# A change to a kernel

A Trainium2 kernel in raw Bass. Each change is traced through the code before it is run; then its result is given, and at the end why.

## The inputs

The reference program's inputs, by name, type and shape:

~~~text
L0_attn_x: float32 [4, 1024, 256]
L0_attn_miu_x: float32 [1, 1, 256]
L0_attn_lam: float32 [5, 1, 1, 256]
L0_attn_A: float32 [256, 160]
L0_attn_Bp: float32 [5, 32, 256]
L0_attn_td_miu: float32 [1, 1, 256]
L0_attn_tdA: float32 [256, 64]
L0_attn_tdB: float32 [64, 256]
L0_attn_u: float32 [4, 64]
L0_attn_Wk: float32 [256, 256]
L0_attn_Wv: float32 [256, 256]
L0_attn_Wr: float32 [256, 256]
L0_attn_Wo: float32 [256, 256]
L0_attn_Wg1: float32 [256, 160]
L0_attn_Wg2: float32 [160, 256]
L0_attn_gamma: float32 [256]
L0_attn_beta: float32 [256]
L0_ffn_Wr: float32 [256, 8]
L0_ffn_br: float32 [8]
L0_ffn_W1: float32 [8, 256, 512]
L0_ffn_b1: float32 [8, 512]
L0_ffn_W2: float32 [8, 512, 256]
L0_ffn_b2: float32 [8, 256]
~~~

## The kernel

This version passes the check below. Parts that the changes do not touch are left out, as marked.

~~~python
from contextlib import ExitStack
import numpy as np
import concourse.bass as bass
from concourse import mybir
F32 = mybir.dt.float32
F32R = mybir.dt.float32r
I32 = mybir.dt.int32
U32 = mybir.dt.uint32
ALU = mybir.AluOpType
ACT = mybir.ActivationFunctionType
AX = mybir.AxisListType
P = 128
NB, T, C = 4, 1024, 256
TOK = NB * T
CC = C // P
HEAD = 64
H2 = P // HEAD
NT = TOK // P
NCH = T // P
HID, E = 512, 8
HC = HID // P
LORA, NS = 32, 5
# ... lines 23 to 29 left out
UB = NB // 2
UN = UB * P
# ... lines 32 to 51 stand in the diff
NLEV = len(LEVELS)
NPAIR = NLEV + 1
LSTEP = 512 // (CC * UB)
NGROW = 7
NJ = 2 * NB
TC5 = NS * P
CSN, CRN = 64, 64
def seq(u, c):
    return 2 * c + u
# ... lines 61 to 67 stand in the diff
            return ctx.enter_context(nc.sbuf_tensor(name, shape, dt))
        xnT = sb("xnT", [P, CC, NB, T + 1])
        w1 = sb("w1", [P, E * CC * HID])
        w2 = sb("w2", [P, E * HC * C])
        b1c = sb("b1c", [P, E * HC])
        bst = sb("bst", [P, NS, C], F32R)
# ... lines 74 to 80 left out
        con = sb("con", [P, NCONST])
        msk = sb("msk", [P, len(LEVELS), LEAF], U32)
        brr = sb("brr", [P, E])
        S = sb("S", [P, 2, UB * CC, P])
# ... lines 85 to 91 left out
        spare = sb("spare", [P, FT])
        of_row = sb("of_row", [P, FT, 2])
# ... lines 94 to 96 left out
        cd = sb("cd", [P, 2, NS, UN])
        mix = sb("mix", [P, 3, CC, UB, P])
        ba = sb("ba", [P, CC, UB, P])
# ... lines 100 to 102 left out
        V = sb("V", [P, 2, UB, C])
        tg = sb("tg", [P, 2, UN + UB * QT])
        tw = sb("tw", [UB * TDR, P])
        AT = sb("AT", [P, 2, H2, CC, UB, P])
        AP_ = sb("AP_", [P, H2, CC, UB, LEAF])
        Ku = sb("Ku", [P, CC, UB, P])
        sq = sb("sq", [P, UB, C])
        yn = sb("yn", [P, UB, C])
        z = sb("z", [P, UB, C])
        Kt, zT = yn, sq
        res = sb("res", [P, 2, UB, C])
        xs = sb("xs", [P, 2, C])
        xsT = sb("xsT", [P, CC, P])
        w1s = sb("w1s", [P, CC, HC, P])
# ... lines 117 to 122 stand in the diff
        F2 = ctx.enter_context(nc.psum_tensor("F2", [P, 1024], F32))
        YB = ctx.enter_context(nc.psum_tensor("YB", [P, 1024], F32))
        G = [G2[:, 0:512], G2[:, 512:1024]]
        FA, FB = F2[:, 0:512], F2[:, 512:1024]
        LL = ctx.enter_context(nc.psum_tensor("LL", [P, 1024], F32))
        L = [LL[:, 0:512], LL[:, 512:1024]]
# ... lines 129 to 132 left out
        cdh_d = nc.dram_tensor("cdh_d", [LORA, CODES], F32, kind="Internal").ap()
# ... lines 134 to 146 left out
        def flat(a):
            return a.rearrange("p b n -> p (b n)")
# ... lines 149 to 155 left out
        aT = AT[:, 0].rearrange("p h c b n -> p (h c b n)")
        aT1 = AT[:, 1].rearrange("p h c b n -> p (h c b n)")
        rout = aT1[:, 0:NROUTE]
        xall = w1[:, 0:NT * C].rearrange("p (n c) -> p n c", n=NT)
# ... lines 160 to 168 stand in the diff
        braw = mix[:, :, :, :, :].rearrange("p s c b n -> p (s c b n)")[:, 0:NS * C].rearrange("p (s n) -> p s n", s=NS)
        mhalf = small[:, 59:60]
# ... lines 171 to 181 left out
        def pair_of(j):
            return G if j % 2 == 0 else [FA, FB]
        def kept(d, j, t):
            return d[:, TC5 * (4 * j + t):TC5 * (4 * j + t + 1)]
# ... lines 186 to 200 stand in the diff
            at = 0 if B == 1 else sum(COLS // b for b in (1, 2, 4, 8, 16, 32, 64) if b < B)
# ... lines 202 to 210 stand in the diff
            eng.wait_ge(s["h"], NJ)
            eng.wait_ge(s["hi"], NJ)
            eng.wait_ge(s["lo"], NJ)
            eng.wait_ge(s["ls"], 1)
        def tensor_program(pe):
            def ln_transpose(j):
# ... lines 217 to 220 left out
                elif j > 1:
                    pe.wait_ge(s["sc"], j - 1)
                for cc in range(CC):
                    for t in range(4):
                        i1 = pe.transpose(pair_of(j)[cc][:, P * t:P * (t + 1)], xtok[:, 4 * j + t, cc * P:(cc + 1) * P], ident)
                i1.then_inc(s["tr"])
            def ln_logits(j):
                pe.wait_ge(s["tc"], j + 1)
                if j == 0:
                    pe.wait_ge(s["c1"], 48)
                for t in range(4):
                    n = 4 * j + t
                    for cc in range(CC):
                        i1 = pe.matmul(L[0][:, n * E:(n + 1) * E], xrow(j, 1)[:, cc, t * P:(t + 1) * P], wrt[:, cc, :], start=(cc == 0), stop=(cc == 1))
                i1.then_inc(s["lg"])
            def ln_codes(j):
                pe.wait_ge(s["xx"], j + 1)
                if j:
                    pe.wait_ge(s["h"], j)
                for g in range(NS):
                    for cc in range(CC):
                        for t in range(4):
                            i1 = pe.matmul(YB[LORA * t:LORA * (t + 1), g * P:(g + 1) * P], wA[:, cc, LORA * g:LORA * (g + 1)],
                                           xxb[j % 2][:, cc, t * P:(t + 1) * P], start=(cc == 0), stop=(cc == 1), tile_position=(0, LORA * t))
                i1.then_inc(s["hm"])
# ... lines 246 to 265 stand in the diff
                elif n == 3:
                    pe.wait_ge(s["d"], q + 1)
                else:
                    pe.wait_ge(s["m"], nth(u, c, 3))
# ... lines 270 to 273 left out
            def decay_down(u, c):
                q = seq(u, c)
                pe.wait_ge(s["x"], nth(u, c, 0))
                pe.wait_ge(s["m"], nth(u, c, 0))
# ... lines 278 to 283 left out
            def decay_up(u, c):
# ... lines 285 to 298 left out
            def key(u, c):
                q = seq(u, c)
                pe.wait_ge(s["x"], nth(u, c, 1))
                pe.wait_ge(s["d"], q + 1)
                project(u, c, "k", wk, 1).then_inc(s["km"])
# ... lines 304 to 317 left out
            def gate_down(u, c):
# ... lines 319 to 329 left out
            def level(u, c, li):
# ... lines 331 to 354 left out
            def block(u, c):
# ... lines 356 to 374 left out
            def read_out(u, c, b):
                q = seq(u, c)
                if b == 0:
                    if c == NCH - 1:
                        pe.wait_ge(s["gr"], NGROW * (q + 1))
                    pe.wait_ge(s["spread"], q + 1)
                    pe.wait_ge(s["v"], q + 1)
                    if q > 1:
# ... lines 383 to 388 stand in the diff
                    for h in range(H2):
                        i1 = pe.matmul(Y[:, at + HEAD * h:at + HEAD * (h + 1)], AT[:, u, h, cc, b, :],
                                       V[:, u, b, cc * P + h * HEAD:cc * P + (h + 1) * HEAD], start=False, stop=(h == H2 - 1))
# ... lines 392 to 431 left out
            def tokens(f):
# ... lines 433 to 440 stand in the diff
                    i1 = pe.transpose(FA[:, cc * P:(cc + 1) * P], xs[:, f % 2, cc * P:(cc + 1) * P], ident)
                i1.then_inc(s["fxt"])
                number[f] = pe.value_load(expert[0:1, f:f + 1], min_val=0, max_val=E - 1)
            def hidden(f):
                pe.wait_ge(s["fx"], f + 1)
                if f:
                    pe.wait_ge(s["fy"], f)
                pe.wait_ge(s["fw"], f + 1)
                for k in range(HC):
                    for cc in range(CC):
                        i1 = pe.matmul(FB[:, k * P:(k + 1) * P], w1s[:, cc, k, :], xsT[:, cc, :], start=(cc == 0), stop=(cc == 1))
                i1.then_inc(s["fhm"])
            def down(f):
                pe.wait_ge(s["fh"], f + 1)
                if f == 0:
                    pe.wait_ge(s["ew2"], 128)
                for k in range(HC):
                    i1 = pe.matmul(FB[:, 0:C], hsT[:, k, :], w2[:, bass.ds(number[f] * (HC * C) + k * C, C)], start=(k == 0), stop=(k == HC - 1))
                i1.then_inc(s["fym"])
            def half(h):
                u, c = h % 2, h // 2
                fa, fb, fc = tiles_of(h)
# ... lines 463 to 474 left out
                if fa is not None:
                    down(fa)
                decay_up(u, c + 1)
                level(*v, 1)
# ... lines 479 to 546 stand in the diff
            level(1, c, 0)
            tokens(LAST[0])
            level(1, c, 1)
# ... lines 550 to 576 left out
        def vector_program(dve):
# ... lines 578 to 604 left out
            def low_codes(j):
                dve.wait_ge(s["hi"], j + 1)
                if j > 1:
                    dve.wait_ge(s[f"cl{j % 2}"], CSN * (j // 2))
                dve.tensor_tensor(codes_l[j % 2].bitcast(F32R), codes_f[j % 2], codes_h[j % 2], ALU.subtract).then_inc(s["lo"])
# ... lines 610 to 614 left out
            def weights():
                dve.wait_ge(s["c2"], 80)
                dve.tensor_copy(bst[:, :, :], braw).then_inc(s["step"])
                dve.wait_ge(s["step"], 1)
                at = slice(2 * LORA, 4 * LORA)
                dve.tensor_tensor(bst[at, :, :], braw[at, :, :], bst[at, :, :].bitcast(F32), ALU.subtract).then_inc(s["bst"])
            def centred():
# ... lines 622 to 624 left out
                dve.tensor_reduce(mwv, wv3, AX.X, ALU.add).then_inc(s["step"])
                dve.wait_ge(s["step"], 2)
                dve.tensor_scalar(mwv, mwv, 1.0 / HEAD, None, ALU.mult).then_inc(s["step"])
                dve.wait_ge(s["step"], 3)
                dve.tensor_tensor(wv3, wv3, bcast(mwv, HEAD), ALU.subtract).then_inc(s["wvc"])
            def area(n):
                return flat(res[:, n // 2, :, :])[:, 256 * (n % 2):256 * (n % 2) + 256].rearrange("p (t e) -> p t e", e=E)
            ex, oh, pre, tot = (area(n) for n in range(4))
            Lg = lgs.rearrange("p (t e) -> p t e", e=E)
            m1 = small[:, 0:NT]
            tl, en = small[:, 32:40], small[:, 40:48]
            rank8 = rout[:, RANK8:RANK8 + NT * E].rearrange("p (t e) -> p t e", e=E)
# ... lines 637 to 646 stand in the diff
                dve.wait_ge(s["step"], 7)
                dve.tensor_tensor(ex, ex, bcast(m1, E), ALU.mult).then_inc(s["ve"])
                dve.wait_ge(s["ve"], NJ + 1)
                dve.tensor_reduce(prob[:, :], ex, AX.X, ALU.max).then_inc(s["ve"])
                dve.wait_ge(s["ve"], NJ + 2)
                dve.tensor_tensor(oh, ex, bcast(prob[:, :], E), ALU.is_equal).then_inc(s["ve"])
                dve.wait_ge(s["ve"], NJ + 3)
                dve.wait_ge(s["c2"], 80)
                dve.tensor_tensor(oh, oh, rank8, ALU.mult).then_inc(s["ve"])
                dve.wait_ge(s["ve"], NJ + 4)
                dve.tensor_reduce(m1, oh, AX.X, ALU.max).then_inc(s["ve"])
# ... lines 658 to 666 stand in the diff
            def tiles_of_experts():
                cnt = ex[:, NT - 1, :]
# ... lines 669 to 683 left out
            def places_of_tiles():
# ... lines 685 to 692 left out
                dve.scalar_tensor_tensor(entry[:, :], placef[:, 1, :], float(FT), placef[:, 0, :], ALU.mult, ALU.add).then_inc(s["ent"])
# ... lines 694 to 700 stand in the diff
                tno = rout[0:1, TILE_NO:TILE_NO + FT * (E - 1)].rearrange("p (j e) -> p j e", e=E - 1)
                w2c = flat(res[0:1, 1, :, :])[:, 0:FT * (E - 1)].rearrange("p (j e) -> p j e", e=E - 1)
                ef = small[0:1, 0:FT]
                dve.wait_ge(s["slot"], 1)
# ... lines 705 to 725 stand in the diff
                else:
                    dve.wait_ge(s["km"], q + 1)
                bk = bank(u, c, f"m{n}")
# ... lines 729 to 735 stand in the diff
                buf = mixture(u, c, n)
                dve.tensor_tensor(buf, buf, xunit(u, c, 1), ALU.add).then_inc(s["x"])
            def key(u, c):
                q = seq(u, c)
                dve.wait_ge(s["km"], q + 1)
                dve.wait_ge(s["d"], q + 1)
                if q > 1:
                    dve.wait_ge(s["kT"], q - 1)
                dve.scalar_tensor_tensor(flat4(K[:, u]), D[:, u, 0:COLS], 1.0, bank(u, c, "k")[:, :], ALU.min, ALU.mult).then_inc(s["k"])
            def level(u, c, li):
# ... lines 746 to 778 left out
            def levels(u, c, *of):
                for li in of:
                    level(u, c, li)
                    if li:
                        grow(u, c, LEVELS[li], li - 1)
# ... lines 784 to 826 left out
            def expert_out(f):
                dve.wait_ge(s["fym"], f + 1)
                dve.wait_ge(s["bp"], f + 1)
                if f > 1:
                    dve.wait_ge(s[f"ys{f % 2}"], 16 * (f // 2))
                dve.scalar_tensor_tensor(ys[:, f % 2, :], FB[:, 0:C], of_row[:, f, 1:2], b2t[:, f % 2, :], ALU.mult, ALU.add).then_inc(s["fy"])
            def half(h):
                u, c = h % 2, h // 2
                fa, fb, fc = tiles_of(h)
# ... lines 836 to 840 left out
                levels(*v, 0)
                mixed(u, c + 1, 2)
                if fa is not None:
# ... lines 844 to 851 stand in the diff
                add_state(u, c)
                mixed(u, c + 1, 3)
                added(u, c + 1, 3)
                variance(u, c)
                levels(*v, 3)
# ... lines 857 to 870 stand in the diff
            moments(0)
            for j in range(NJ):
# ... lines 873 to 877 left out
                if j > 1:
                    low_codes(j - 2)
                if j == 2:
                    weights()
# ... lines 882 to 926 stand in the diff
            c = NCH - 1
            levels(1, c, 0)
            levels(1, c, 1)
# ... lines 930 to 947 left out
        def scalar_program(act):
# ... lines 949 to 954 left out
            def columns(j):
# ... lines 956 to 963 left out
                i1.then_inc(s["sc"])
            def codes(j):
                act.wait_ge(s["hm"], j + 1)
                if j > 1:
                    act.wait_ge(s["lo"], j - 1)
                act.activation(codes_f[j % 2].rearrange("p (t g) -> p t g", g=NS), YB[:, 0:TC5].rearrange("p (g t) -> p t g", g=NS), ACT.Tanh).then_inc(s["h"])
                act.wait_ge(s["h"], j + 1)
# ... lines 971 to 976 stand in the diff
                act.activation(ex, ex, ACT.Exp).then_inc(s["exp"])
            def decay_down(u, c):
                q = seq(u, c)
                act.wait_ge(s["tA"], q + 1)
                if q:
                    act.wait_ge(s["tB"], q)
                act.activation(tw[:, :], bank(u, c, "tw")[:, 0:P], ACT.Tanh).then_inc(s["tw"])
            def decay(u, c):
# ... lines 985 to 1004 left out
            def gate_down(u, c):
                q = seq(u, c)
                act.wait_ge(s["gm"], q + 1)
                if q > 1:
                    act.wait_ge(s["gg"], q - 1)
                act.activation(tg[:, u, :], bank(u, c, "tg")[:, 0:UN + UB * QT], ACT.Tanh).then_inc(s["tg"])
            def bonus(u, c):
# ... lines 1012 to 1019 left out
            def block(u, c):
                q = seq(u, c)
                act.wait_ge(s["lev"], NPAIR * (q + 1))
                if q > 1:
                    act.wait_ge(s["y"], q - 1)
                act.activation(AT[0:LEAF, u, :, :, :, LEAF:P].rearrange("p h c b n -> p (h c b) n"), pairs[0:LEAF, :, 0:LEAF], ACT.Copy).then_inc(s["big"])
            def spread(u, c):
                act.wait_ge(s["a"], NLEV * (seq(u, c) + 1))
                for k in range(P // LEAF):
                    at = slice(LEAF * k, LEAF * (k + 1))
                    i1 = act.activation(AT[at, u, :, :, :, at].rearrange("p h c b n -> p (h c b) n"),
                                        AP_[at, :, :, :, :].rearrange("p h c b n -> p (h c b) n"), ACT.Copy)
                i1.then_inc(s["spread"])
            def key_back(u, c):
                q = seq(u, c)
# ... lines 1035 to 1042 stand in the diff
                act.wait_ge(s["y"], q + 1)
                if q:
                    act.wait_ge(s["om"], q)
                act.activation(flat(sq), Y[:, :], ACT.Square).then_inc(s["sq"])
            def gated_back(u, c):
                act.wait_ge(s["zt"], seq(u, c) + 1)
                act.activation(flat(zT), Y[:, :], ACT.Copy).then_inc(s["zc"])
# ... lines 1050 to 1055 left out
            def last_bias(f):
                act.wait_ge(s[f"b2{f % 2}"], 16 * (f // 2 + 1))
                if f == 0:
                    act.wait_ge(s["back"], 16)
                act.activation(b2t[:, f % 2, :], b2t[:, f % 2, :], ACT.Copy, scale=of_row[:, f, 1:2]).then_inc(s["bp"])
            number = {}
            def tokens(f):
                act.wait_ge(s["fxt"], f + 1)
                if f:
                    act.wait_ge(s["fhm"], f)
                act.activation(xsT[:, :, :].rearrange("p c n -> p (c n)"), FA[:, 0:C], ACT.Copy).then_inc(s["fx"])
                number[f] = act.value_load(expert[0:1, f:f + 1], min_val=0, max_val=E - 1)
            def weights(f):
                if f:
                    act.wait_ge(s["fhm"], f)
                else:
                    act.wait_ge(s["ew1"], 144)
                    act.wait_ge(s["ex"], 1)
                n = act.value_load(expert[0:1, f:f + 1], min_val=0, max_val=E - 1)
                act.activation(w1s[:, :, :, :].rearrange("p c k n -> p (c k n)"), w1[:, bass.ds(n * (CC * HID), CC * HID)], ACT.Copy).then_inc(s["fw"])
            def rectified(f):
                act.wait_ge(s["fhm"], f + 1)
                if f:
                    act.wait_ge(s["fym"], f)
                for k in range(HC):
                    i1 = act.activation(hsT[:, k, :], FB[:, k * P:(k + 1) * P], ACT.Relu, bias=b1c[:, bass.ds(number[f] * HC + k, 1)])
                i1.then_inc(s["fh"])
            def half(h):
                u, c = h % 2, h // 2
                fa, fb, fc = tiles_of(h)
# ... lines 1086 to 1091 left out
                if fa is not None:
                    rectified(fa)
# ... lines 1094 to 1112 stand in the diff
                spread(*v)
                out(u, c)
            act.dma_start(vec[:, :], io["vec"]).then_inc(s["cv"], 16)
            act.dma_start(con[:, :], io["con"]).then_inc(s["cn"], 16)
            for dst, src in ((wrt, io["Wr"].rearrange("(c p) n -> p c n", p=P)),
                             (wA, io["A"].rearrange("(c p) n -> p c n", p=P)), (brr[:, :], io["br"].partition_broadcast(P))):
                act.dma_start(dst, src).then_inc(s["c1"], 16)
# ... lines 1120 to 1157 stand in the diff
            tokens(LAST[0])
            last_bias(LAST[0])
# ... lines 1160 to 1180 left out
        def gpsimd_program(pool):
            def inverse_deviation(j):
                rs = moments_of(j)[2]
# ... lines 1184 to 1190 stand in the diff
                pool.tensor_tensor(gy, gv, mhalf[:, 0:1].broadcast_to([P, UB * GROUPS]), ALU.pow).then_inc(s["gy"])
            def tokens(f):
                if f == 0:
                    pool.wait_ge(s["srow"], 1)
# ... lines 1195 to 1202 stand in the diff
                pool.wait_ge(s[landed[-1][0]], landed[-1][1])
                landed.append((name, count))
            def expert_rows(f):
                if f == 0:
                    pool.wait_ge(s["drow"], 2)
                pool.wait_ge(s["fy"], f + 1)
                after_last_sum(f"ys{f % 2}", 16 * (f // 2 + 1))
                pool.indirect_dma_start(io["out"], bass.IndirectOffsetOnAxis(dst_row[:, f:f + 1], 0), ys[:, f % 2, :], None,
                                        compute_op=ALU.add).then_inc(s[f"ys{f % 2}"], 16)
            def attention_rows(u, c):
                pool.wait_ge(s["o"], seq(u, c) + 1)
                after_last_sum(f"st{u}", 16 * (c + 1))
                pool.dma_start(ores[c, u, :, :, :], res[:, u, :, :], accum_op=ALU.add).then_inc(s[f"st{u}"], 16)
            def half(h):
                u, c = h % 2, h // 2
                fa, fb, fc = tiles_of(h)
                if fa is not None:
                    tokens(fa + 2)
                if h:
# ... lines 1222 to 1255 stand in the diff
            tokens(LAST[2])
# ... lines 1257 to 1266 left out
        def sync_program(sp):
            def load(j):
                sp.dma_start(xall[:, 4 * j:4 * j + 4, :], xdr[j, :, :, :]).then_inc(s[f"x{j}"], 16)
            def keep_codes(j):
                if j < NJ - 1:
                    sp.wait_ge(s["hi"], j + 1)
                    for t in range(4):
                        sp.dma_start(kept(cdh_d, j, t), codes_h[j % 2][LORA * t:LORA * (t + 1), :]).then_inc(s[f"ch{j % 2}"], 16)
                sp.wait_ge(s["lo"], j + 1)
                for t in range(4):
                    sp.dma_start(kept(cdl_d, j, t), codes_l[j % 2][LORA * t:LORA * (t + 1), :]).then_inc(s[f"cl{j % 2}"], 16)
            def codes(u, c):
# ... lines 1279 to 1284 stand in the diff
                                 src[:, :, UB * u:UB * (u + 1), c * P:(c + 1) * P]).then_inc(s[f"cr{u}"], 16)
            def bias(f):
                if f > 1:
                    sp.wait_ge(s["fy"], f - 1)
                e = sp.value_load(expert[0:1, f:f + 1], min_val=0, max_val=E - 1)
                sp.dma_start(b2t[:, f % 2, :], io["b2"][bass.ds(e * C, C)].partition_broadcast(P)).then_inc(s[f"b2{f % 2}"], 16)
# ... lines 1291 to 1302 left out
            for dst, src in (
# ... lines 1304 to 1312 left out
                sp.dma_start(dst, src).then_inc(s["w"], 16)
            sp.wait_ge(s["z_pool"], 2)
            sp.dma_start(xn_d[0:1, :], hsT[0:1, 0:CC, :]).then_inc(s["xk"], 16)
            sp.dma_start(tile_d.rearrange("(p f) o -> p (f o)", f=FT), hsT[:, 0:1, 0:2 * FT]).then_inc(s["tz"], 16)
            for j in range(NJ):
                sp.wait_ge(s["xna"], j + 1)
# ... lines 1319 to 1338 stand in the diff
            for k in range(NCH):
                at = slice(NB * P * k, NB * P * (k + 1))
                sp.dma_start(io["out"][at, :], io["x"][at, :]).then_inc(s["out"], 16)
            sp.dma_start(io["out"][TOK:TOK + P, :], io["x"][0:P, :]).then_inc(s["out"], 16)
# ... lines 1343 to 1346 left out
            sp.wait_ge(s["out"], 16 * (NCH + 1))
            sp.wait_ge(s["st0"], 16 * NCH)
            sp.wait_ge(s["st1"], 16 * NCH)
# ... lines 1350 to 1356 left out
def constants():
    con = np.zeros((P, NCONST), np.float32)
    con[:, IDN:IDN + P] = np.eye(P)
    a = np.arange(P)
    rout = np.zeros((P, NROUTE), np.float32)
    con[:, TRI:TRI + P] = a[:, None] < a[None]
    con[:, ONE:ONE + P] = 1
    rout[:, RANK8:RANK8 + NT * E] = np.tile(E - np.arange(E), NT)
# ... lines 1365 to 1372 stand in the diff
        at = (s == t) if B == 0 else (s // (2 * B) == t // (2 * B)) & (s % (2 * B) < B) & (t % (2 * B) >= B)
        msk[:, n, 0:LEAF if B == 0 else LEAF // 2] = at if B == 0 else at.reshape(P, -1, 2, B)[:, :, 1].reshape(P, LEAF // 2)
    return con, rout, msk
def kernel(**inp):
# ... lines 1377 to 1379 left out
    con, rout, msk = constants()
# ... lines 1381 to 1392 left out
    io = {k: nc.dram_tensor(f"in_{k}", v.shape, mybir.dt.from_np(v.dtype), kind="ExternalInput").ap()
          for k, v in arrays.items()}
    io["out"] = nc.dram_tensor("out", (TOK + P, C), F32, kind="ExternalOutput").ap()
# ... lines 1396 to 1398 left out
~~~

## The check

Each version is built for the chip and then run in the instruction-level simulator with its race detector on. The run must end, and the outputs must be finite and agree with the reference within bounds. A version can fail by a data race, a semaphore race, a deadlock, NaN or inf, wrong values, a read of memory that it has not written, or a refusal by the build. The simulator fills memory that was never written with NaN and refuses most reads of bytes that still belong to an earlier tile. The race detector takes semaphore waits and drains, with what follows from them, as order. Queue order serves between TensorE's matmuls and transposes, except in the row-tile case below; on another engine it does not order a compute instruction's write after an earlier compute instruction's read, whatever the distance. It also counts as data races, when nothing orders them, two engines on one PSUM bank and 32-partition quadrant, reads included; two matmuls from different row tiles of one tiling mode into one bank and quadrant; and two Pool instructions in which different Q7 cores both read or both write the same 16 partitions, the cores being counted from each operand's start partition. A wait on an engine's compute instruction covers its earlier compute instructions. Most reads of SBUF or PSUM bytes last written under another tensor's name are refused, padding included.

## Change 1, to the kernel above

~~~diff
--- before.py
+++ after.py
@@ -32,20 +32,20 @@
 QT = P // 4
 NU = 2 * NCH
 FT = (TOK + E * (P - 1)) // P
-EACH = [2 + h % 2 for h in range(NU - 2)]
+EACH = [0 if h == 0 else 2 if h > 3 and h % 3 == 1 else 3 for h in range(NU - 2)]
 FIRST = [sum(EACH[:h]) for h in range(NU - 1)]
 LAST = list(range(FIRST[-1], FT))
 MX, TDM, UU, LAM = [CC * n for n in range(4)]
 NVEC = LAM + CC * NS
 IDN, TRI, ONE = 0, P, 2 * P
-NCONST = 3 * P
+SPARE = 3 * P
+NCONST = SPARE + 1
 RANK8 = 0
 TILE_AT = RANK8 + E * NT
 TILE_NO = TILE_AT + E * NT
 IOTA = TILE_NO + FT * (E - 1)
 ROW = IOTA + P
-SPARE = ROW + NT
-NROUTE = SPARE + FT
+NROUTE = ROW + NT
 CODES = NS * TOK
 COLS = CC * UN
 CHUNK_TOT = sum(COLS // B for B in (1, 2, 4, 8, 16, 32, 64))
@@ -61,7 +61,7 @@
 def other(u, c):
     return (1, c) if u == 0 else (0, c + 1)
 def nth(u, c, n):
-    return 2 * n + u + 1 if c == 0 else 5 * seq(u, c) + n + 1
+    return 5 * seq(u, c) + n + 1
 def program(nc, io):
     with ExitStack() as ctx:
         def sb(name, shape, dt=F32):
@@ -117,6 +117,7 @@
         hsT = sb("hsT", [P, HC, P])
         ys = sb("ys", [P, 2, C])
         b2t = sb("b2t", [P, 2, C])
+        cdx = sb("cdx", [P, TC5])
         gn2 = sb("gn2", [P, 2, UB * GROUPS])
         gv, gy = (gn2[:, n, :] for n in range(2))
         G2 = ctx.enter_context(nc.psum_tensor("G2", [P, 1024], F32))
@@ -160,9 +161,8 @@
         xxb = [D[:, u, :].rearrange("p (c n) -> p c n", c=CC) for u in range(2)]
         xtok = w2[:, 0:NT * C].rearrange("p (n c) -> p n c", n=NT)
         codes_f = [t[:, :, :, :, :].rearrange("p u c b n -> p (u c b n)")[:, 0:TC5] for t in (R, K)]
-        cdf = cd[:, :, :, :].rearrange("p u s n -> p (u s n)")
-        codes_h = [cdf[:, 2 * u * TC5:(2 * u + 1) * TC5] for u in range(2)]
-        codes_l = [cdf[:, (2 * u + 1) * TC5:(2 * u + 2) * TC5] for u in range(2)]
+        codes_h = [V[:, :, :, :].rearrange("p u b c -> p (u b c)")[:, 0:TC5], S[:, :, :, :].rearrange("p u g i -> p (u g i)")[:, 0:TC5]]
+        codes_l = [aT[:, 0:TC5], cdx[:, :]]
         lgs = w1s[:, 0, :, :].rearrange("p k n -> p (k n)")[:, 0:NT * E]
         wA = tg[:, 0, 0:CC * GR].rearrange("p (c n) -> p c n", c=CC)
         wrt = w1s[:, 1, 0, 0:CC * E].rearrange("p (c n) -> p c n", c=CC)
@@ -186,15 +186,9 @@
         def xunit(u, c, shift):
             return xnT[:, :, UB * u:UB * (u + 1), c * P + shift:c * P + shift + P]
         def mixture(u, c, n):
-            if (u, c) == (1, 0):
-                return (yn, z, sq)[n % 3][:, :, :].rearrange("p b n -> p (b n)").rearrange("p (c b n) -> p c b n", c=CC, b=UB)
             return mix[:, n % 3, :, :, :]
         def mixed_in(u, c, n, cc):
             return mixture(u, c, n)[:, cc, :, :].rearrange("p b n -> p (b n)")
-        def steps(u, c):
-            if (u, c) == (1, 0):
-                return xs[:, :, :].rearrange("p t c -> p (t c)").rearrange("p (c b n) -> p c b n", c=CC, b=UB)
-            return ba[:, :, :, :]
         def tiles_of(h):
             return ([None] * 3 + list(range(FIRST[h], FIRST[h] + EACH[h])))[-3:]
         def totals(u, B):
@@ -202,9 +196,9 @@
             return D[:, u, at:at + COLS // B]
         USE = {n: i for i, n in enumerate(("m0", "m1", "tw", "m2", "d", "k", "m3", "v", "m4", "r", "tg"))}
         def bank(u, c, name):
-            return [FA, FB][USE[name] % 2] if (u, c) == (1, 0) else G[(USE[name] + u) % 2]
+            return G[(USE[name] + u) % 2]
         def both(u, c):
-            return (F2 if (u, c) == (1, 0) else G2)[:, :].rearrange("p (b n) -> p b n", b=UB)
+            return G2[:, :].rearrange("p (b n) -> p b n", b=UB)
         def setup_done(eng):
             eng.wait_ge(s["sc"], NJ)
             eng.wait_ge(s["hm"], NJ)
@@ -246,20 +240,19 @@
             def counts():
                 oh = flat(res[:, 0, :, :])[:, 256:512]
                 pe.wait_ge(s["step"], 8)
-                pe.matmul(FA[:, 0:NT * E], con[:, TRI:TRI + P], oh, start=True, stop=True)
-                pe.matmul(FB[:, 0:NT * E], con[:, ONE:ONE + P], oh, start=True, stop=True).then_inc(s["cnt"])
+                pe.matmul(L[1][:, 0:NT * E], con[:, TRI:TRI + P], oh, start=True, stop=True)
+                pe.matmul(L[1][:, NT * E:2 * NT * E], con[:, ONE:ONE + P], oh, start=True, stop=True).then_inc(s["cnt"])
             def mixed(u, c, n):
                 q = seq(u, c)
                 if n == 0:
                     pe.wait_ge(s[f"cr{u}"], CRN * (c + 1))
-                    if q > 1:
+                    if q:
                         pe.wait_ge(s["r"], q)
-                        if q == 2:
-                            pe.wait_ge(s["tg"], 1)
-                    elif q:
-                        pe.wait_ge(s["step"], 9)
+                    else:
+                        pe.wait_ge(s["bst"], 1)
+                        pe.wait_ge(s["sc"], NJ - 1)
                 elif n == 1:
-                    if q > 1:
+                    if q:
                         pe.wait_ge(s["tg"], q)
                 elif n == 2:
                     pe.wait_ge(s["m"], nth(u, c, 1))
@@ -383,6 +376,8 @@
                         pe.wait_ge(s["S_new"], q - 1)
                     if q:
                         pe.wait_ge(s["zc"], q)
+                    else:
+                        pe.wait_ge(s["z_pool"], 4)
                 for cc in range(CC):
                     at = b * C + cc * P
                     pe.matmul(Y[:, at:at + P], R[:, u, cc, b, :], S[:, u, b * CC + cc, :], start=True, stop=False)
@@ -433,8 +428,6 @@
                 pe.wait_ge(s[f"xs{f % 2}"], 16 * (f // 2 + 1))
                 if f == 0:
                     pe.wait_ge(s["ex"], 1)
-                    pe.wait_ge(s["r"], 2)
-                    pe.wait_ge(s["tg"], 2)
                 else:
                     pe.wait_ge(s["fh"], f)
                 for cc in range(CC):
@@ -479,68 +472,76 @@
                 read_out(u, c, 1)
                 key(u, c + 1)
                 level(*v, 2)
-                tokens(fb)
+                if fb is not None:
+                    tokens(fb)
                 state(u, c)
                 mixed(u, c + 1, 3)
                 value(u, c + 1)
-                hidden(fb)
+                if fb is not None:
+                    hidden(fb)
                 level(*v, 3)
                 mixed(u, c + 1, 4)
                 receptance(u, c + 1)
                 level(*v, 4)
-                down(fb)
-                tokens(fc)
+                if fb is not None:
+                    down(fb)
+                if fc is not None:
+                    tokens(fc)
                 level(*v, 5)
                 gate_up(u, c)
-                hidden(fc)
+                if fc is not None:
+                    hidden(fc)
                 level(*v, 6)
                 gated_back(u, c)
                 gate_down(u, c + 1)
                 block(*v)
                 output(u, c)
-                down(fc)
-            for j in range(NJ + 1):
-                if j < NJ:
-                    ln_transpose(j)
+                if fc is not None:
+                    down(fc)
+            for j in range(NJ):
+                ln_transpose(j)
                 if j:
                     ln_logits(j - 1)
+                if j == NJ - 1:
+                    mixed(0, 0, 0)
+                    mixed(0, 0, 1)
+                if j:
                     ln_codes(j - 1)
-            counts()
-            setup_done(pe)
-            pe.wait_ge(s["bst"], 1)
+            ln_logits(NJ - 1)
             pe.wait_ge(s["w"], 256)
-            mixed(0, 0, 0)
-            mixed(1, 0, 0)
-            mixed(0, 0, 1)
-            mixed(1, 0, 1)
             decay_down(0, 0)
-            decay_down(1, 0)
+            ln_codes(NJ - 1)
             mixed(0, 0, 2)
             decay_up(0, 0)
-            mixed(1, 0, 2)
+            counts()
             key(0, 0)
-            decay_up(1, 0)
             mixed(0, 0, 3)
-            key(1, 0)
-            mixed(1, 0, 3)
             pe.wait_ge(s["wvc"], 1)
             value(0, 0)
             mixed(0, 0, 4)
             receptance(0, 0)
-            pe.wait_ge(s["z_pool"], 4)
+            setup_done(pe)
+            pe.wait_ge(s["step"], 9)
             level(0, 0, 0)
+            mixed(1, 0, 0)
+            gate_down(0, 0)
+            level(0, 0, 1)
+            mixed(1, 0, 1)
+            level(0, 0, 2)
+            decay_down(1, 0)
+            mixed(1, 0, 2)
+            level(0, 0, 3)
+            decay_up(1, 0)
+            level(0, 0, 4)
+            key(1, 0)
+            mixed(1, 0, 3)
+            level(0, 0, 5)
             value(1, 0)
             mixed(1, 0, 4)
-            level(0, 0, 1)
+            level(0, 0, 6)
             receptance(1, 0)
-            gate_down(0, 0)
-            level(0, 0, 2)
+            block(0, 0)
             gate_down(1, 0)
-            level(0, 0, 3)
-            level(0, 0, 4)
-            level(0, 0, 5)
-            level(0, 0, 6)
-            block(0, 0)
             for h in range(NU - 2):
                 half(h)
             c = NCH - 1
@@ -637,10 +638,11 @@
             def step(n, i1):
                 i1.then_inc(s["step"])
                 dve.wait_ge(s["step"], n)
-            def probabilities():
+            def less_maximum():
                 dve.wait_ge(s["ls"], 1)
                 step(4, dve.tensor_reduce(m1, Lg, AX.X, ALU.max))
                 dve.tensor_tensor(ex, Lg, bcast(m1, E), ALU.subtract).then_inc(s["step"])
+            def probabilities():
                 dve.wait_ge(s["exp"], 1)
                 step(6, dve.tensor_reduce(m1, ex, AX.X, ALU.add))
                 dve.reciprocal(m1, m1).then_inc(s["step"])
@@ -658,9 +660,7 @@
                 dve.wait_ge(s["ve"], NJ + 5)
                 dve.tensor_tensor(oh, rank8, bcast(m1, E), ALU.is_equal).then_inc(s["step"])
             def totals_of_tiles():
-                dve.wait_ge(s["cnt"], 1)
-                dve.tensor_copy(pre, FA[:, 0:NT * E].rearrange("p (t e) -> p t e", e=E))
-                step(9, dve.tensor_copy(tot, FB[:, 0:NT * E].rearrange("p (t e) -> p t e", e=E)))
+                dve.wait_ge(s["step"], 9)
                 for e in range(E):
                     i1 = dve.tensor_tensor_scan(ex[:, :, e], tot[:, :, e], tot[:, :, e], 0.0, ALU.add, ALU.bypass)
                 step(10, i1)
@@ -694,7 +694,7 @@
             def rows_of_tiles():
                 dve.wait_ge(s["back"], 16)
                 dve.tensor_copy(src_row[:, :], of_row[:, :, 0]).then_inc(s["srow"])
-                dve.scalar_tensor_tensor(spare[:, :], of_row[:, :, 0], 0.0, rout[:, SPARE:SPARE + FT], ALU.is_equal, ALU.mult).then_inc(s["drow"])
+                dve.scalar_tensor_tensor(spare[:, :], of_row[:, :, 0], 0.0, con[:, SPARE:SPARE + 1].broadcast_to([P, FT]), ALU.is_equal, ALU.mult).then_inc(s["drow"])
                 dve.wait_ge(s["drow"], 1)
                 dve.scalar_tensor_tensor(dst_row[:, :], of_row[:, :, 0], -1.0, spare[:, :], ALU.add, ALU.add).then_inc(s["drow"])
             def experts_of_tiles():
@@ -705,21 +705,18 @@
                 step(21, dve.tensor_tensor(w2c, tno, en[0:1, 0:E - 1].rearrange("p (o e) -> p o e", o=1).broadcast_to([1, FT, E - 1]), ALU.is_ge))
                 step(22, dve.tensor_reduce(ef, w2c, AX.X, ALU.add))
                 dve.tensor_copy(expert[:, :], ef).then_inc(s["ex"])
-            def difference(u, c):
-                q = seq(u, c)
-                dve.tensor_tensor(steps(u, c), xunit(u, c, 0), xunit(u, c, 1), ALU.subtract).then_inc(s["ba"])
             def mixed(u, c, n):
                 q = seq(u, c)
                 dve.wait_ge(s["mm"], nth(u, c, n))
                 dve.wait_ge(s["ba"], q + 1)
                 if n == 0:
-                    if q > 1:
+                    if q:
                         dve.wait_ge(s["rm"], q)
                 elif n == 1:
-                    if q > 1:
+                    if q:
                         dve.wait_ge(s["gm"], q)
                 elif n == 2:
-                    if q > 1:
+                    if q:
                         dve.wait_ge(s["vm"], q)
                 elif n == 3:
                     dve.wait_ge(s["tA"], q + 1)
@@ -729,7 +726,7 @@
                 for cc in range(CC):
                     i1 = dve.scalar_tensor_tensor(
                         mixed_in(u, c, n, cc), bk[:, cc * UN:(cc + 1) * UN], cvec(LAM + CC * n, cc),
-                        steps(u, c)[:, cc, :, :].rearrange("p b n -> p (b n)"), ALU.add, ALU.mult)
+                        ba[:, cc, :, :].rearrange("p b n -> p (b n)"), ALU.add, ALU.mult)
                 i1.then_inc(s["m"])
             def added(u, c, n):
                 dve.wait_ge(s["m"], nth(u, c, n))
@@ -844,8 +841,6 @@
                     expert_out(fa)
                 added(u, c + 1, 2)
                 levels(*v, 1)
-                if h == 0:
-                    rows_of_tiles()
                 key(u, c + 1)
                 decay_state(u, c)
                 levels(*v, 2)
@@ -857,14 +852,18 @@
                 normed(u, c)
                 mixed(u, c + 1, 4)
                 levels(*v, 4)
-                expert_out(fb)
+                if fb is not None:
+                    expert_out(fb)
+                if h == 0:
+                    rows_of_tiles()
                 affine(u, c)
                 levels(*v, 5)
                 added(u, c + 1, 4)
                 gated(u, c)
                 levels(*v, 6)
                 grow(*v, 64, 6)
-                expert_out(fc)
+                if fc is not None:
+                    expert_out(fc)
             dve.wait_ge(s["z_pool"], 1)
             dve.wait_ge(s["cv"], 16)
             dve.tensor_scalar(omx, vec[:, MX:MX + CC], -1.0, 1.0, ALU.mult, ALU.add).then_inc(s["omx"])
@@ -882,45 +881,48 @@
                 elif j == 4:
                     centred()
             shifted(NJ - 1)
+            mixed(0, 0, 0)
+            added(0, 0, 0)
             low_codes(NJ - 2)
+            mixed(0, 0, 1)
+            added(0, 0, 1)
             logits()
+            less_maximum()
+            mixed(0, 0, 2)
+            added(0, 0, 2)
             low_codes(NJ - 1)
             probabilities()
-            difference(0, 0)
+            key(0, 0)
+            mixed(0, 0, 3)
+            added(0, 0, 3)
             totals_of_tiles()
+            mixed(0, 0, 4)
+            added(0, 0, 4)
             tiles_of_experts()
+            setup_done(dve)
+            dve.wait_ge(s["z_pool"], 3)
+            levels(0, 0, 0)
             places()
             slots()
             places_of_tiles()
-            setup_done(dve)
-            mixed(0, 0, 0)
-            added(0, 0, 0)
-            difference(1, 0)
+            levels(0, 0, 1)
             mixed(1, 0, 0)
             added(1, 0, 0)
-            mixed(0, 0, 1)
-            added(0, 0, 1)
+            levels(0, 0, 2)
             mixed(1, 0, 1)
             added(1, 0, 1)
-            mixed(0, 0, 2)
-            added(0, 0, 2)
-            key(0, 0)
+            levels(0, 0, 3)
             mixed(1, 0, 2)
             added(1, 0, 2)
-            mixed(0, 0, 3)
-            added(0, 0, 3)
+            levels(0, 0, 4)
+            experts_of_tiles()
             key(1, 0)
-            experts_of_tiles()
             mixed(1, 0, 3)
             added(1, 0, 3)
-            dve.wait_ge(s["z_pool"], 4)
-            levels(0, 0, 0)
-            mixed(0, 0, 4)
-            added(0, 0, 4)
-            levels(0, 0, 1)
+            levels(0, 0, 5)
             mixed(1, 0, 4)
             added(1, 0, 4)
-            levels(0, 0, 2, 3, 4, 5, 6)
+            levels(0, 0, 6)
             grow(0, 0, 64, 6)
             for h in range(NU - 2):
                 half(h)
@@ -971,6 +973,11 @@
                 if j > 1:
                     act.wait_ge(s[f"ch{j % 2}"], CSN * (j // 2))
                 act.activation(codes_h[j % 2].bitcast(F32R), codes_f[j % 2], ACT.Copy).then_inc(s["hi"])
+            def counted():
+                act.wait_ge(s["cnt"], 1)
+                for n in range(2):
+                    i1 = act.activation(flat(res[:, 1, :, :])[:, 256 * n:256 * (n + 1)], L[1][:, 256 * n:256 * (n + 1)], ACT.Copy)
+                i1.then_inc(s["step"])
             def exponentials():
                 ex = flat(res[:, 0, :, :])[:, 0:256]
                 act.wait_ge(s["step"], 5)
@@ -1035,8 +1042,6 @@
                 act.wait_ge(s["kT"], q + 1)
                 if q:
                     act.wait_ge(s["z"], q)
-                else:
-                    act.wait_ge(s["gm"], 2)
                 act.activation(flat(Kt), BB[:, :], ACT.Copy).then_inc(s["kt"])
             def squares(u, c):
                 q = seq(u, c)
@@ -1094,19 +1099,26 @@
                     weights(fa + 1)
                 decay(u, c + 1)
                 squares(u, c)
-                tokens(fb)
-                last_bias(fb)
+                if fb is not None:
+                    tokens(fb)
+                    last_bias(fb)
                 value(u, c + 1)
-                rectified(fb)
-                weights(fb + 1)
+                if fb is not None:
+                    rectified(fb)
+                    weights(fb + 1)
+                if h == 0:
+                    weights(0)
                 receptance(u, c + 1)
-                tokens(fc)
-                last_bias(fc)
+                if fc is not None:
+                    tokens(fc)
+                    last_bias(fc)
                 bonus(u, c + 1)
-                rectified(fc)
+                if fc is not None:
+                    rectified(fc)
                 gated_back(u, c)
                 gate_down(u, c + 1)
-                weights(fc + 1)
+                if fc is not None:
+                    weights(fc + 1)
                 if v == (1, 0):
                     act.wait_ge(s["z_pool"], 5)
                 block(*v)
@@ -1120,38 +1132,39 @@
             act.wait_ge(s["z_pool"], 1)
             act.activation(small[:, 60:61], mhalf, ACT.Identity)
             act.wait_ge(s["omx"], 1)
-            for j in range(NJ + 2):
+            for j in range(NJ + 1):
                 if j < NJ:
                     normalise(j)
                 if j > 1:
                     codes(j - 2)
                 if j < NJ:
                     columns(j)
+            act.wait_ge(s["w"], 256)
+            decay_down(0, 0)
+            codes(NJ - 1)
             j = NJ - 1
             act.wait_ge(s["hi"], NJ)
             for t in range(4):
                 act.dma_start(kept(cdh_d, j, t), codes_h[j % 2][LORA * t:LORA * (t + 1), :]).then_inc(s[f"ch{j % 2}"], 16)
-            setup_done(act)
             exponentials()
-            act.wait_ge(s["w"], 256)
-            decay_down(0, 0)
-            decay_down(1, 0)
             decay(0, 0)
-            decay(1, 0)
+            counted()
             bonus(0, 0)
             act.wait_ge(s["bst"], 1)
+            act.wait_ge(s["lo"], NJ)
+            act.wait_ge(s["ch0"], CSN * NB)
             value(0, 0)
             receptance(0, 0)
+            gate_down(0, 0)
+            decay_down(1, 0)
+            decay(1, 0)
             value(1, 0)
             receptance(1, 0)
-            gate_down(0, 0)
+            bonus(1, 0)
+            act.wait_ge(s["z_pool"], 4)
+            block(0, 0)
+            spread(0, 0)
             gate_down(1, 0)
-            block(0, 0)
-            act.wait_ge(s["z_pool"], 4)
-            spread(0, 0)
-            act.wait_ge(s["ex"], 1)
-            bonus(1, 0)
-            weights(0)
             for h in range(NU - 2):
                 half(h)
             c = NCH - 1
@@ -1184,7 +1197,13 @@
                 pool.wait_ge(s["ve"], j + 1)
                 pool.tensor_tensor(rs, rs, mhalf[:, 0:1].broadcast_to([P, 4]), ALU.pow).then_inc(s["rs"])
             def difference(u, c):
-                pool.wait_ge(s["m"], nth(u, c, 0) - 1)
+                q = seq(u, c)
+                if q:
+                    pool.wait_ge(s["m"], 5 * q)
+                if q < 2:
+                    pool.wait_ge(s["tc"], 4 * u + 3)
+                elif c == NCH // 2:
+                    pool.wait_ge(s["tc"], NJ)
                 pool.tensor_tensor(ba[:, :, :, :], xunit(u, c, 0), xunit(u, c, 1), ALU.subtract).then_inc(s["ba"])
             def deviation(u, c):
                 pool.wait_ge(s["gv"], seq(u, c) + 1)
@@ -1195,8 +1214,6 @@
                     pool.wait_ge(s["xk"], 16 * (NJ + 1))
                 if f > 1:
                     pool.wait_ge(s["fxt"], f - 1)
-                else:
-                    pool.wait_ge(s["m"], nth(1, 0, 4))
                 pool.indirect_dma_start(xs[:, f % 2, :], None, xn_d, bass.IndirectOffsetOnAxis(src_row[:, f:f + 1], 0)).then_inc(s[f"xs{f % 2}"], 16)
             landed = [("out", 16 * (NCH + 1))]
             def after_last_sum(name, count):
@@ -1222,34 +1239,45 @@
                     attention_rows((h - 1) % 2, (h - 1) // 2)
                 if fa is not None:
                     expert_rows(fa)
-                tokens(fb + 2)
+                if fb is not None:
+                    tokens(fb + 2)
                 deviation(u, c)
-                expert_rows(fb)
-                tokens(fc + 2)
+                if h == 0:
+                    tokens(0)
+                    tokens(1)
+                if fb is not None:
+                    expert_rows(fb)
+                if fc is not None:
+                    tokens(fc + 2)
                 if c + 1 + u < NCH:
                     difference(1 - u, c + 1 + u)
-                expert_rows(fc)
+                if fc is not None:
+                    expert_rows(fc)
             pool.memset(mhalf, -0.5)
             pool.memset(xnT[:, :, :, 0:1], 0.0).then_inc(s["z_pool"])
             pool.memset(hsT[:, :, :], 0.0).then_inc(s["z_pool"])
             pool.wait_ge(s["z_pool"], 2)
-            pool.memset(S[:, :, :, :], 0.0)
             pool.memset(AP_[:, :, :, :, :], 0.0).then_inc(s["z_pool"])
-            pool.memset(aT, 0.0).then_inc(s["z_pool"])
             for j in range(NJ):
                 inverse_deviation(j)
+                if j == 6:
+                    difference(0, 0)
+            pool.wait_ge(s["lo"], NJ)
+            pool.wait_ge(s["ch1"], CSN * NB)
+            pool.memset(S[:, :, :, :], 0.0)
+            pool.wait_ge(s["cl0"], CSN * NB)
+            pool.memset(aT, 0.0).then_inc(s["z_pool"])
+            difference(1, 0)
             pool.wait_ge(s["ent"], 2)
             pool.wait_ge(s["tz"], 16)
             for t in range(NT):
                 pool.indirect_dma_start(tile_d, bass.IndirectOffsetOnAxis(entry[:, t:t + 1], 0), kept_of[:, t, :], None).then_inc(s["kept"], 16)
-            difference(0, 1)
+                if t == 18:
+                    difference(0, 1)
             pool.wait_ge(s["kept"], 16 * NT)
             pool.dma_start(of_row[:, :, :], tile_d.rearrange("(p f) o -> p f o", f=FT)).then_inc(s["back"], 16)
             pool.wait_ge(s["ex"], 1)
-            pool.wait_ge(s["drow"], 1)
             pool.memset(aT1, 0.0).then_inc(s["z_pool"])
-            tokens(0)
-            tokens(1)
             for h in range(NU - 2):
                 half(h)
             c = NCH - 1
@@ -1279,6 +1307,9 @@
                 q = seq(u, c)
                 if c:
                     sp.wait_ge(s["mm"], nth(u, c - 1, 4))
+                if c == NCH // 2:
+                    sp.wait_ge(s["ch1"], CSN * NB)
+                    sp.wait_ge(s["cl1"], CSN * NB)
                 for k in range(4):
                     src = (cdl_d if k % 2 else cdh_d).rearrange("r (s b t) -> r s b t", s=NS, b=NB)
                     sp.dma_start(cd[LORA * k:LORA * (k + 1), u, :, :].rearrange("r s (b n) -> r s b n", b=UB),
@@ -1319,20 +1350,20 @@
                 sp.wait_ge(s["xnd"], j + 1)
                 sp.dma_start(xkr[j, :, :, :], xtok[:, 4 * j:4 * j + 4, :]).then_inc(s["xk"], 16)
                 keep_codes(j)
-            for u in range(2):
-                sp.wait_ge(s[f"ch{u}"], CSN * NB)
-                sp.wait_ge(s[f"cl{u}"], CSN * NB)
-            codes(0, 0)
-            codes(1, 0)
+                if j in (3, 7):
+                    u = j // 4
+                    sp.wait_ge(s["ch0"], CSN * (j // 2 + 1))
+                    sp.wait_ge(s["cl0"], CSN * (j // 2 + 1))
+                    codes(u, 0)
             sp.dma_start(b1c[:, :], io["b1c"]).then_inc(s["ew1"], 16)
+            for e in range(E):
+                sp.dma_start(w1[:, e * CC * HID:(e + 1) * CC * HID].rearrange("p (c n) -> p c n", c=CC),
+                             io["W1"][e].rearrange("(c p) n -> p c n", p=P)).then_inc(s["ew1"], 16)
             sp.wait_ge(s["xk"], 16 * (NJ + 1))
             sp.wait_ge(s["tr"], NJ)
             for e in range(E):
                 sp.dma_start(w2[:, e * HC * C:(e + 1) * HC * C].rearrange("p (c n) -> p c n", c=HC),
                              io["W2"][e].rearrange("(c p) n -> p c n", p=P)).then_inc(s["ew2"], 16)
-            for e in range(E):
-                sp.dma_start(w1[:, e * CC * HID:(e + 1) * CC * HID].rearrange("p (c n) -> p c n", c=CC),
-                             io["W1"][e].rearrange("(c p) n -> p c n", p=P)).then_inc(s["ew1"], 16)
             codes(0, 1)
             sp.wait_ge(s["ex"], 1)
             bias(0)
@@ -1365,8 +1396,8 @@
     rout[:, TILE_AT:TILE_AT + E * NT] = np.tile(P * np.arange(NT), E)
     rout[:, TILE_NO:IOTA] = np.repeat(np.arange(FT), E - 1)
     rout[:, IOTA:ROW] = a
-    rout[:, ROW:SPARE] = 1 + P * np.arange(NT) + a[:, None]
-    rout[:, SPARE:] = 1 + TOK + a[:, None]
+    rout[:, ROW:] = 1 + P * np.arange(NT) + a[:, None]
+    con[:, SPARE] = 1 + TOK + a
     msk = np.zeros((P, len(LEVELS), LEAF), np.uint32)
     s, t = (a % LEAF)[:, None], np.arange(LEAF)[None]
     for n, B in enumerate(LEVELS):
~~~

### Trace

Step 1. Inventory, in diff order.
- Constants: `EACH` becomes 0 for h=0, then 2 or 3; `SPARE` moves from `rout` to column 384 of `con`; `nth` is uniform, 5q+n+1.
- Buffers: new `cdx` [P, 640] fp32. `codes_h` moves from `cd` to `V` and `S`, `codes_l` to `aT` and `cdx`. The special `(1, 0)` mixture, steps and banks go.
- Tensor: `counts` uses `L[1]`; `mixed` has new waits; the (0,0) front end moves into the LN loop, (1,0) between levels; `tokens`, `hidden` and `down` become conditional.
- Vector: `less_maximum` is split off, `totals_of_tiles` reads copies, and work is reordered.
- Scalar: new `counted`, `setup_done` removed, `lo` and `ch0` waits added.
- Pool: `difference` takes all units and waits on `tc`; the memsets of `S` and `aT` move after the code stores.
- Sync: `codes(0, 0)` and `codes(1, 0)` move inside the j loop, waits on `ch1`/`cl1` move to c == NCH//2, W1 loads before W2.

Step 2. `EACH`. NU = 16, so h runs 0..13. The values are 0,3,3,3,2 (h=4), 3,3,2 (7), 3,3,2 (10), 3,3,2 (13), which sum to 34. FT = (4096 + 8·127)//128 = 5112//128 = 39. `FIRST` has 15 entries and ends at 34, so `LAST` is 34..38, five tiles. The old list summed to 7·5 = 35, leaving 4. The printed tail uses `LAST[0]` and `LAST[2]`; the rest of that tail is left out.

Step 3. Reuse of `V` by `codes_h[0]`. Are all its readers done before `value(0, 0)` writes V? The scalar engine waits `lo` ≥ NJ and `ch0` ≥ CSN·NB = 256. Even j are 0, 2, 4, 6, each with four DMAs of 16, making 256. Those two waits cover the subtraction and the stores.

Step 4. Reuse of `S` and `aT`. Pool waits `lo` ≥ NJ and `ch1` ≥ 256 before `pool.memset(S...)`, then `cl0` ≥ 256 before `pool.memset(aT, 0.0)`. Odd j (1, 3, 5, 7) give 256, with j=7's high part issued by the scalar engine. Both are full totals, so a partial count cannot meet them. `z_pool` then goes to 4, which the first `read_out` and the scalar `block(0, 0)` await. Closed.

Step 5. `codes_f[1]` is K, and `key(0, 0)` writes K on the vector engine. `low_codes(7)` reads K earlier on that queue. Queue order alone does not order the write after that read, but `probabilities` comes between and its step 6 wait is on a later vector instruction, which covers `low_codes(7)`. The scalar reader is covered by `hi`. For R, `act.wait_ge(s["lo"], NJ)` precedes `receptance(0, 0)`.

Step 6. The early code loads. Is all that `codes(0, 0)` reads from DRAM written by j == 3? The waits are `ch0` ≥ 64·(3//2+1) = 128 and `cl0` ≥ 128, covering j = 0 and 2 only. That suits a layout in which b, t of the source name the same token that j produced.

Step 7. The stored layout. `codes_f[j % 2].rearrange("p (t g) -> p t g", g=NS)` is filled from `YB` by token and group, so a column is 5·token+g within 640 columns. `kept(d, j, t)` is `d[:, TC5*(4j+t) : TC5*(4j+t+1)]`, so the DRAM position is 5·(global token)+g. Block j occupies 2560j to 2560j+2559: j=3 has 7680–10239, j=6 has 15360–17919.

Step 8. The read layout. `"r (s b t) -> r s b t"` with s=5, b=4, t=1024 puts (s,b,t) at 4096s+1024b+t. For u=0, c=0 the runs (b=0 and b=1, t 0..127) are:
- s=0: 0–127 and 1024–1151, block 0.
- s=1: 4096–4223 and 5120–5247, blocks 1 and 2.
- s=2: 8192–8319 and 9216–9343, block 3.
- s=3: 12288–12415 and 13312–13439, blocks 4 and 5.
- s=4: 16384–16511 and 17408–17535, block 6.
So the read spans blocks 0 to 6, not just 0 and 2. The old code waited for both parities at 256 before either load, and that removed loop closed this.

Step 9. Block 3 against the load. At j=3 sync issues `sp.dma_start(kept(cdh_d, j, t), codes_h[1]...)` on `ch1` and the low part on `cl1`, then waits only on `ch0` and `cl0`, and then issues the load on the same queue. Does that queue order them? The Trainium skill's DMA page says a DMA that reads what an earlier one wrote can see stale data even on one engine and queue, and that only the completion semaphore orders them. Could another wait carry it? For block 1, the scalar engine's `ch1` ≥ 64 before the j=3 write to `codes_h[1]`, passed on through `hi` ≥ 4, does order it, and `low_codes(3)` on `cl1` likewise. For block 3, the next wait of that kind precedes j=5, whose `hi` sync awaits only in a later trip. Nothing orders block 3's stores with the load.

Step 10. Blocks 4 to 6. `keep_codes(4)` to `keep_codes(6)` come after the load on the sync queue, so their stores are issued after it. No `cr0` wait precedes them, so they race with the read as well. If the read comes first, as the issue order suggests, positions 12288 and up of `cdh_d` and `cdl_d` are unwritten and hold NaN in the simulator. Each of the four DMAs of `codes(0, 0)` carries all five s.

Step 11. `codes(1, 0)` at j=7 waits `ch0`/`cl0` ≥ 256 only. For u=1, s=4, b=3 its positions are 19456–19583, in block 7 (17920–20479), on `ch1`/`cl1`. It has the same fault.

Step 12. The remaining places. `counted` copies `L[1]` after `cnt`, and its increment makes `step` 9. `tokens(0)` on Pool waits `srow`, which `rows_of_tiles` raises at h=0. `con[:, SPARE:SPARE+1].broadcast_to` is an ordinary SBUF operand. `cdx` is 2560 bytes a partition; the whole total cannot be formed.

Step 13. The finding: `codes(0, 0)` reads DRAM blocks 3 to 6 with no order against their stores. The conflict with block 3 is certain to be unordered and is met at the first load; NaN from the unwritten blocks follows from the same load, so NaN or an unwritten read could be named instead. The forecast is a data race on `cdh_d`/`cdl_d`.

Verdict before the run: it fails with a data race (chance of passing: 4 in 100).

### Result

The version failed with a data race.

~~~text
RaceCondition: Single-core race (core 0)
READ(cdh_d) without proper synchronization with prior op WRITE(cdh_d) that updates s_ch1 to 80, but this READ only waited on s_ch1 >= 64. Both are SDMA packets (numbered per (queue, engine) ring, over the whole run, in the order their producers registered them): prior is packets on HWDGE queue of SP (qSPDynamicHW) engines 0,1,2,3,4,5,6,7,8,9,10,11,12,13,14,15 (#59 on engine 0); current is packets on HWDGE queue of SP (qSPDynamicHW) engines 0,1,2,3,4,5,6,7,8,9,10,11,12,13,14,15 (#67 on engine 0): same ring (engine 0), but no packet from #59 up to (not including) #67 carries DMB, and a bit on th [cut]
Prior Instruction I-12531 :  SP DMACopy wait:S[s_hi]>=4 out=[dt.float32@cdh_d_set+7680:[[20480, 32], [1, 640]]] in=[dt.float32@S_set:[[1024, 32], [1, 640]]] queue=qSPDynamicHW mode=Copy oob_is_err=True cce_op=AluOpType.bypass single_packet=False ant_dge_precooked=True  update:S[s_ch1]+=16
Current Instruction I-12542 :  SP DMACopy wait:S[s_cl0]>=128 out=[dt.float32@cd_set:[[2560, 32], [128, 10], [1, 128]]] in=[dt.float32@cdh_d_set:[[4096, 160], [1024, 2], [1, 128]]] queue=qSPDynamicHW mode=Copy oob_is_err=True cce_op=AluOpType.bypass single_packet=False ant_dge_precooked=False  update:S[s_cr0]+=16
~~~

## Trying a fix

Steps 8 and 9 found this: SP's `codes(0, 0)` read of `cdh_d` waited for s_ch1 only up to 64, while block 3's first store at +7680 raises it to 80. Steps 10 and 11 name blocks 4 to 7. Waits alone would deadlock, so the front end must follow block 6's codes.

~~~diff
--- before.py
+++ after.py
@@ -503,9 +503,9 @@
                 if j:
                     ln_logits(j - 1)
+                if j:
+                    ln_codes(j - 1)
                 if j == NJ - 1:
                     mixed(0, 0, 0)
                     mixed(0, 0, 1)
-                if j:
-                    ln_codes(j - 1)
             ln_logits(NJ - 1)
             pe.wait_ge(s["w"], 256)
@@ -882,7 +882,7 @@
                     centred()
             shifted(NJ - 1)
+            low_codes(NJ - 2)
             mixed(0, 0, 0)
             added(0, 0, 0)
-            low_codes(NJ - 2)
             mixed(0, 0, 1)
             added(0, 0, 1)
@@ -1351,9 +1351,9 @@
                 sp.dma_start(xkr[j, :, :, :], xtok[:, 4 * j:4 * j + 4, :]).then_inc(s["xk"], 16)
                 keep_codes(j)
-                if j in (3, 7):
-                    u = j // 4
-                    sp.wait_ge(s["ch0"], CSN * (j // 2 + 1))
-                    sp.wait_ge(s["cl0"], CSN * (j // 2 + 1))
-                    codes(u, 0)
+                if j > 5:
+                    for k in range(2):
+                        sp.wait_ge(s[f"ch{k}"], CSN * ((j + 2 - k) // 2))
+                        sp.wait_ge(s[f"cl{k}"], CSN * ((j + 2 - k) // 2))
+                    codes(j - 6, 0)
             sp.dma_start(b1c[:, :], io["b1c"]).then_inc(s["ew1"], 16)
             for e in range(E):
~~~

At j=6 the waits are 256 on `ch0`/`cl0` and 192 on `ch1`/`cl1`, covering blocks 0 to 6; at j=7 all four are 256. Block 7's increments follow waits for 192, so those counts are safe. `ln_codes(6)` and `low_codes(6)` now precede the waiting work, and `ln_codes(7)` can stay late. A block 7 store touches none of the bytes of `codes(0, 0)`. The main risk is a second fault in the many reused buffers or left-out waits. Chance of passing: 72 in 100.

The patched version passed the check.

The run confirms that the three edits together pass; none was tested alone, and the patched version was not run on a chip. They cure the fault: `codes(0, 0)` waits for the stores of blocks 0 to 6, `codes(1, 0)` for all eight. Given up are the load at j = 3 and the two mixtures issued ahead of block 6's codes. The sync engine's waits for `ch1` and `cl1` at `c == NCH // 2` are now redundant and could go.

## Why change 1 failed

The deciding rule is that one ring does not order a DMA's read after an earlier DMA's write; the completion semaphore does. It comes from the message and from the Trainium skill's DMA page. Before the change, the sync engine waited for `ch` and `cl` of both parities at 256 ahead of either load.

A chip would be harmed: the stores of blocks 4 to 6 are issued only after the load at j = 3.

The trace in hindsight. The forecast was right. Steps 8 and 9 decided it: the block arithmetic recounts correctly, and the value 64 passed through `hi` is the one printed in the message.

Step 2 is false: "which sum to 34". The values 0,3,3,3,2,3,3,2,3,3,2,3,3,2 sum to 35, so "`LAST` is 34..38, five tiles" should read 35..38, four tiles, as before. This did not bear on the verdict.

The result settles step 9 for block 3. Step 10 is false for block 6 where it says "No `cr0` wait precedes them", and so is step 13 where it counts block 6 as unordered: the tensor engine's `mixed(0, 0, 0)` waits `cr0` >= 64 before `ln_codes(6)`, whose `hm` leads through `hi` >= 7 to the stores of j = 6. Those stores are therefore ordered after the load, which reads block 6 unwritten rather than racing with it; the verdict does not change. That same order is why the patched version had to move `mixed(0, 0, 0)` behind block 6's codes on both engines.

No message reports the rest of steps 10 and 11. That `codes(1, 0)` is not ordered after block 7's stores follows from the printed waits. For blocks 4 and 5 the printed waits show that no semaphore orders their stores with the load, and that they are issued after it. Step 10's word "race" is not shown for them: within one ring a later write does come after an earlier read, and only packets on different engines would be unordered. Either way the load does not wait for these blocks. The patched version has neither: it loads at j = 6 and 7 with both parities awaited.

To carry over. When a DRAM load is moved earlier into the loop that stores its data, compute from both access patterns which iterations' columns it reads, and check that a completion wait covers every one of them, in each parity's semaphore. Then check that no engine waits for the load before it has done its part of those stores.
